# Two-layer graph attention, grouped-query attention and a top-two expert feed-forward

A Trainium2 kernel in raw Bass, and a series of changes to it. Each change is traced through the code, then its result is given.

The kernel runs four batches through a two-layer graph attention (`gat`), a normalisation (`prep`), and a tail of grouped-query attention followed by a mixture of experts. Every compute engine walks the same `PLAN` of steps and does the work that its step tables name. Batch 1 uses a second set of graph-attention buffers, which is lent from tail tiles such as `qT`, `kT` and `prob` and from PSUM banks 0 to 2. Semaphores with absolute counts order the engines, among them `full` and `free` per tail bank, `z_free`, `t_free` and `o_free` per graph-attention bank, and `setup_done` for the tables that DVE prepares. Several loaded constants first rest in tiles that later steps overwrite, for example `qkw` and `causal_in` in `hid`.

## The kernel

This version passes the check below. Parts that the changes do not touch are left out, as marked.

~~~python
import concourse.bass as bass
from concourse import mybir
from contextlib import ExitStack
import math
import numpy as np
F32 = mybir.dt.float32
I32 = mybir.dt.int32
BF16 = mybir.dt.bfloat16
ALU = mybir.AluOpType
ACT = mybir.ActivationFunctionType
AX = mybir.AxisListType
P = 128
B, N, D = 4, 256, 256
T = N // P
KT = D // P
F_IN = 64
H, FO = 8, 32
FE = FO + 1
NP = 3
KZ = NP * 2 * H
HQ, HKV, HD = 16, 4, 128
G = HQ // HKV
E, I = 8, 176
EI = E * I
JT = EI // P
NU = 2 * T * 2
QU = (HQ + HKV) // G * T
LN_EPS, RMS_EPS = 1e-5, 1e-6
SCALE = float(HD) ** -0.5
MASKED = -1e30
MAGIC = 0x5F3759DF
C_ID = 0
C_PICK = C_ID + P
C_ONE = C_PICK + H
C_SELF = C_ONE + H
C_NEIGH = C_SELF + 1
C_TRI = C_NEIGH + 1
C_KEPT = C_TRI + E * E
C_COS = C_KEPT
C_SIN = C_COS + T * HD
C_CAUSAL = C_SIN + T * HD
C_END = C_CAUSAL + P
def constants():
    c = np.zeros((P, C_END), np.float32)
    c[:, C_ID:C_ID + P] = np.eye(P)
    c[:, C_CAUSAL:C_CAUSAL + P] = np.where(np.arange(P)[None, :] > np.arange(P)[:, None], MASKED, 0.0)
    freqs = (np.float32(1.0) / np.float32(1e6) ** (np.arange(0, HD, 2, dtype=np.float32) / np.float32(HD))).astype(np.float32)
    angle = np.outer(np.arange(N, dtype=np.float32), freqs).astype(np.float32)
    cos, sin = np.cos(angle), np.sin(angle)
    for t in range(T):
        rows = slice(t * P, (t + 1) * P)
        c[:, C_COS + t * HD:C_COS + (t + 1) * HD] = np.concatenate([cos[rows], cos[rows]], 1)
        c[:, C_SIN + t * HD:C_SIN + (t + 1) * HD] = np.concatenate([-sin[rows], sin[rows]], 1)
    for p in range(NP):
        for h in range(H):
            self_row, neigh_row = p * 2 * H + h, p * 2 * H + H + h
            c[neigh_row, C_PICK + h] = 1.0
            c[self_row, C_ONE + h] = 1.0
            c[self_row, C_SELF] = 1.0
            c[neigh_row, C_NEIGH] = 1.0
    for e in range(E):
        c[:, C_TRI + e * E:C_TRI + e * E + e] = 1.0
    spread = np.tile(np.repeat(np.eye(E, dtype=np.float32), I, axis=1), (NP, 1))
    return c, spread
N_B, N_P = 64, 36
STEPS = 48
SET, SEQ, XS = (0, 1, 0, 0), (0, 0, 1, 2), 3
BEHIND = 2
TERMS_AT = (1, 22)
PARTS_AT = (2, 24)
PAIRS_AT = (3, 26)
UNIT_AT = ((5, 6, 7, 8, 9, 10, 11, 12), (28, 29, 30, 31, 32, 33, 34, 35))
SCORE_LAG, TRANS_LAG, PV_LAG = 1, 4, 5
ELU_LAG = 1
MASK_AT = (2, 3, 4)
OUT_AT = 20
LN2_AT = (44, 44, 46)
HN_AT = 47
QKV_AT = (1, 2, 3, 4, 5, 6, 7, 8, 9, 10, 11, 11)
TURN_AT = (6, 7, 8, 9, 10, 11, 11, 12, 13, 14)
SCORE_AT = (10, 11, 12, 13, 14, 15, 16, 17, 18, 19, 20, 21)
SUM_AT = (12, 13, 14, 15, 15, 16, 17, 18, 19, 20, 21, 22)
PROBT_AT = (14, 15, 16, 17, 18, 19, 20, 21, 21, 22, 23, 24)
AV_AT = (15, 17, 18, 20, 21, 22, 23, 25)
OPROJ_AT = (24, 25, 26, 27, 28, 29, 30, 31)
NORM2_AT = ((27, 29), (31, 32))
H2T_AT = (31, 34)
GATE_AT = (35,)
HALF_AT = (32, 33, 34, 34)
UPDOWN_AT = (36, 37, 38, 38, 39, 40, 40, 41, 42, 43, 44)
MIXING = ((0, 0, 0), (0, 1, 3), (3, 4, 6), (6, 7, 9), (9, 10, 12), (12, 13, 15), (15, 16, 16)) + ((16, 16, 16),) * (JT - 7)
MIXT_AT = (41, 41)
MIX_AT = (42, 42, 43, 43, 44, 45)
DOWN_AT = (44, 45, 46, 47)
O_PARTS = len(OPROJ_AT) // T
KINDS = (("qkv", QKV_AT), ("turn", TURN_AT), ("score", SCORE_AT), ("probT", PROBT_AT), ("av", AV_AT),
         ("oproj", OPROJ_AT[::O_PARTS]), ("h2T", H2T_AT), ("gate", GATE_AT), ("updown", HALF_AT + UPDOWN_AT[len(HALF_AT):]),
         ("mixT", MIXT_AT), ("mix", MIX_AT), ("down", DOWN_AT[:T]))
assert all(SUM_AT[n] > SCORE_AT[n] and PROBT_AT[n] > SUM_AT[n] for n in range(3 * HKV))
assert all(AV_AT[2 * g] > PROBT_AT[3 * g] and AV_AT[2 * g + 1] > PROBT_AT[3 * g + 2] for g in range(HKV))
assert all(MIX_AT[p] >= UPDOWN_AT[min(2 * p + 1, JT - 1)] for p in range(len(MIX_AT)))
assert MIXT_AT[0] > UPDOWN_AT[6]
def work(s):
    return [(kind, n) for kind, steps in KINDS for n, at in enumerate(steps) if at == s]
def use(s):
    w = [x for x in work(s) if x[0] not in ("oproj", "down", "updown")]
    w += [("updown", n) for n, at in enumerate(UPDOWN_AT) if at == s]
    w += [("oproj", n) for n, at in enumerate(OPROJ_AT[O_PARTS - 1::O_PARTS]) if at == s]
    w += [("down", n) for n, at in enumerate(DOWN_AT[-T:]) if at == s]
    return w
def units(l, a):
    return [k for k, at in enumerate(UNIT_AT[l]) if at == a]
def done(l, t):
    return UNIT_AT[l][NU // T * (t + 1) - 1] + PV_LAG
def summed(s):
    return [n for n, at in enumerate(SUM_AT) if at == s]
SLOW = [("score", n) for n in range(3 * HKV)] + [("updown", n) for n in range(JT) if n not in (2, 3)] + [("qkv", n) for n in range(5)]
SLOW_BANKS, QUICK_BANKS = 2, 3
BANKS = SLOW_BANKS + QUICK_BANKS
PLAN = []
# ... lines 121 to 127 left out
ORDER = [w for s in range(STEPS) for w in work(s)]
PLACE, FILLS = {}, {}
# ... lines 130 to 136 left out
def block_program(nc, x, ctxT, w0, w1, gat_rows, norm_cols, qk_rows, wqkv, wo, wgate, wgu, wd, consts, spread, out):
    ctx = ExitStack()
    with ctx:
        def sb(name, shape, dt=F32):
            return ctx.enter_context(nc.sbuf_tensor(name, shape, dt))
        def pb(name, shape, dt=F32):
            return ctx.enter_context(nc.psum_tensor(name, shape, dt))
        def sem(name):
            return ctx.enter_context(nc.semaphore(name))
# ... lines 146 to 176 left out
        hid = sb("hid", [P, T, D])
        hT = sb("hT", [P, KT, N])
        angles = x1[2][:, :, :].rearrange("p t d -> p (t d)")
        qkw, causal_in = hid[:, 0, :], hid[:, 1, 0:P]
        qT = sb("qT", [P, HQ, N])
        kT = sb("kT", [P, HKV, N])
        v_sb = sb("v_sb", [P, T, HKV * HD])
        prob = sb("prob", [P, 5, 2 * N])
        pT0 = sb("pT0", [P, G, P])
        pT1 = sb("pT1", [P, T, G, P])
        def spare_of(tile, at, size):
            return tile.rearrange("p a n -> p (a n)")[:, at:at + size]
        def lent(tile, at, shape):
            dims = dict(zip("abcd", shape))
            names = " ".join(dims)
            return spare_of(tile, at, math.prod(shape)).rearrange(f"p ({names}) -> p {names}", **dims)
        q_, k_, v_, e_, p1_ = qT[:, :, :], kT[:, :, :], v_sb[:, :, :], prob[:, :, :], pT1[:, :, :, :].rearrange("p m h q -> p (m h) q")
        p0_ = pT0[:, :, :]
        xin = [sb("xin", [P, T, D])[:, :, :], lent(k_, 0, (T, D))]
        cin = [sb("cin", [F_IN, N])[:, :], spare_of(p1_, 0, N)[0:F_IN, :]]
        maskv = [sb("maskv", [P, T, N])[:, :, :], lent(q_, 0, (T, N))]
        feat = [sb("feat", [P, T, H, FE])[:, :, :, :], lent(p1_, N, (T, H, FE))]
        partsT = [sb("partsT", [KZ, N], BF16)[:, :], spare_of(p0_, 0, N // 2)[0:KZ, :].bitcast(BF16)]
        pair_l = [sb("pair_l", [KZ, N], BF16)[:, :], spare_of(p0_, N // 2, N // 2)[0:KZ, :].bitcast(BF16)]
        pair_r = [sb("pair_r", [KZ, H, N], BF16)[:, :, :],
                  spare_of(v_, 0, H * N // 2)[0:KZ, :].bitcast(BF16).rearrange("p (h m) -> p h m", h=H)]
        zs = [sb("zs", [P, 2, 2 * N])[:, :, :], lent(q_, 512, (2, 2 * N))]
        lr = [sb("lr", [P, 2, 2 * N])[:, :, :], lent(q_, 1536, (2, 2 * N))]
        tt = [sb("tt", [P, 3, 2, N])[:, :, :, :], lent(q_, 2560, (3, 2, N))]
        gpT = [sb("gpT", [P, 3, 2, T, P])[:, :, :, :, :],
               lent(e_, 0, (3, 2, T * P)).rearrange("p a h (m i) -> p a h m i", m=T)]
        go = [rows[:, 2 * D:4 * D].rearrange("p (t d) -> p t d", t=T), lent(e_, 1536, (T, D))]
        gex = [sb("gex", [P, T, D])[:, :, :], lent(e_, 2048, (T, D))]
        gT = [sb("gT", [P, KT, N])[:, :, :], lent(k_, 512, (KT, N))]
        wprod = gex[0][:, 0, :]
        early = sb("early", [P, 6, G * HD])[:, :, :]
        raw, sq = early[:, 0:3, :], early[:, 3:6, :]
        m1 = sb("m1", [P, 4, G * HD])
        m2 = sb("m2", [P, 4, G * HD])
        hn = m2[:, 0, :].rearrange("p (t d) -> p t d", t=T)
        ssq = sb("ssq", [P, QU * G])
        rms = sb("rms", [P, QU * G])
        rms_a = sb("rms_a", [P, QU * G])
        h2_v = sb("h2_v", [P, T])
        h2_m = sb("h2_m", [P, T])
        h2_y = sb("h2_y", [P, T])
        h2_a = sb("h2_a", [P, T])
        smx = sb("smx", [P, 3 * HKV, G])
        sneg = sb("sneg", [P, 3 * HKV, G])
        ssum = sb("ssum", [P, 3 * HKV, G])
        srcp = sb("srcp", [P, 3 * HKV, G])
        oT = qT
        late = m1[:, :, :].rearrange("p a (t d) -> p a t d", t=T)
        hid2, osum, h2n = late[:, 0], late[:, 1], late[:, 2]
        ss2 = sb("ss2", [P, T])
# ... lines 232 to 242 left out
        ga = spare[:, 0:N]
        ah = early.rearrange("p a c -> p (a c)")[:, 0:JT * N].rearrange("p (j n) -> p j n", j=JT)
        yo = rows[:, 0:T * D].rearrange("p (t d) -> p t d", t=T)
        spread_in = ah[0:NP * E, :, :].rearrange("p j n -> p (j n)")[:, 0:EI]
        zb0, tb0, ob0 = pb("zb", [P, 512]), pb("tb", [P, 512]), pb("ob", [P, 512])
        bank = [pb(f"bank{k}", [P, 512]) for k in range(BANKS)]
        zb, tb, ob = [zb0, bank[0]], [tb0, bank[1]], [ob0, bank[2]]
        in_cst, in_w0, in_gat = sem("in_cst"), sem("in_w0"), sem("in_gat")
        in_qkv, in_o, in_gu, in_d = sem("in_qkv"), sem("in_o"), sem("in_gu"), sem("in_d")
        out_free = sem("out_free")
# ... lines 253 to 255 left out
        def two(name):
            return [sem(f"{name}{i}") for i in range(2)]
# ... lines 258 to 274 left out
        def z_value(b, l, n):
            return b * 2 * (NU + 1) + l * (NU + 1) + n + 1
        def t_value(b, l, n):
            return b * 2 * (NU + 3) + l * (NU + 3) + n + 1
        def prep_value(b):
            return t_value(b, 1, NU + 2) if b < 3 else t_value(3, 0, 0)
        def unit(b, l, k):
            return b * 2 * NU + l * NU + k
        def rq(g, t, h, n=1):
            at = (2 + 2 * g + t) * G + h
            return rms[:, at:at + n]
        def filled(eng, b, w):
            k, i = PLACE[w]
            eng.wait_ge(full[k], b * FILLS[k] + i + 1)
        def emptied(eng, b, w):
            k, i = PLACE[w]
            eng.wait_ge(free[k], b * FILLS[k] + i + 2)
        def emptied_all(eng, b, ws):
            last = {}
            for w in ws:
                last[PLACE[w][0]] = w
            for w in last.values():
                emptied(eng, b, w)
        def bank_of(w):
            return bank[PLACE[w][0]]
        def full_of(w):
            return full[PLACE[w][0]]
        def free_of(w):
            return free[PLACE[w][0]]
        @block.sync
        def _(sp):
            def load_inputs(b):
                i, q = SET[b], SEQ[b]
                if q:
                    sp.wait_ge(c_used[i], q)
                sp.dma_start(cin[i], ctxT[b]).then_inc(in_c[i], 16)
                if q:
                    sp.wait_ge(x_used[i], q)
                sp.dma_start(xin[i], x[b].rearrange("(t p) d -> p t d", p=P)).then_inc(in_x[i], 16)
            def store(b):
                for t in range(T):
                    sp.wait_ge(y_ready, b * T + t + 1)
                    sp.dma_start(out[b][t * P:(t + 1) * P, :], yo[:, t, :]).then_inc(out_free, 16)
            sp.dma_start(w0x[:, 0:D], w0).then_inc(in_w0, 16)
            sp.dma_start(rows[:, 0:2 * D], gat_rows[:, 0:2 * D]).then_inc(in_w0, 16)
            sp.dma_start(cst[:, :], consts[:, 0:C_KEPT]).then_inc(in_cst, 16)
            load_inputs(0)
            load_inputs(1)
            sp.dma_start(rows[:, 2 * D:6 * D], gat_rows[:, 2 * D:6 * D]).then_inc(in_gat, 16)
            sp.dma_start(w1x[:, :, 0:D], w1.rearrange("(k p) n -> p k n", p=P)).then_inc(in_gat, 16)
            sp.dma_start(spread_in, spread).then_inc(in_gat, 16)
            sp.dma_start(cols[:, :], norm_cols).then_inc(in_gat, 16)
            sp.dma_start(qkw, qk_rows).then_inc(in_gat, 16)
            sp.dma_start(angles, consts[:, C_COS:C_CAUSAL]).then_inc(in_gat, 16)
            sp.dma_start(causal_in, consts[:, C_CAUSAL:C_END]).then_inc(in_gat, 16)
            sp.dma_start(wqkv_sb[:, :, :], wqkv.rearrange("(k p) n -> p k n", p=P)).then_inc(in_qkv, 16)
            sp.dma_start(wo_sb[:, :, :], wo.rearrange("(h p) n -> p h n", p=P)).then_inc(in_o, 16)
            sp.dma_start(wgate_sb[:, :, :], wgate.rearrange("(k p) n -> p k n", p=P)).then_inc(in_gu, 16)
            for m in range(2):
                sp.dma_start(wgu_sb[:, m, :, :], wgu[m].rearrange("(k p) n -> p k n", p=P)).then_inc(in_gu, 16)
            sp.dma_start(wd_sb[:, :, :], wd.rearrange("(j p) n -> p j n", p=P)).then_inc(in_d, 16)
            for b in range(2, B):
                load_inputs(b)
            for b in range(B):
                store(b)
            sp.wait_ge(out_free, 16 * T * (B + 1))
        @block.tensor
        def _(pe):
            def gat(b, a):
                i, q = SET[b], SEQ[b]
                for l in range(2):
                    operands = [(cin[i], w0x)] if l == 0 else [(gT[i][:, k, :], w1x[:, k, :]) for k in range(KT)]
                    if a == TERMS_AT[l]:
                        if l == 0:
                            pe.wait_ge(in_c[i], (q + 1) * 16)
                        else:
                            pe.wait_ge(t_free[i], t_value(q, 0, NU + 2) + 1)
                            pe.nop(nofuse=True)
                        pe.wait_ge(t_free[i], t_value(q, l, 0))
                        for t in range(T):
# ... lines 355 to 357 left out
                        mm.then_inc(t_full[i], 1)
                    if a == PARTS_AT[l]:
                        pe.wait_ge(parts_ready[i], q * 2 + l + 1)
                        pe.wait_ge(t_free[i], t_value(q, l, 1))
# ... lines 362 to 408 left out
            def prep(b, a):
                if a == HN_AT:
                    pe.wait_ge(hn_ready, b + 1)
                    pe.wait_ge(t_free[0], prep_value(b))
                    for k in range(KT):
                        for t in range(T):
                            mm = pe.transpose(tb0[:, (k * T + t) * P:(k * T + t + 1) * P], hn[:, t, k * P:(k + 1) * P], ident)
                    mm.then_inc(t_full[0], 1)
            def experts_in(n, c0, c1):
                ps = bank_of(("updown", n))
                for m in range(2):
                    for k in range(KT):
                        mm = pe.matmul(ps[:, m * N + c0:m * N + c1], wgu_sb[:, m, k, n * P:(n + 1) * P], tokT[:, k, c0:c1],
                                       start=(k == 0), stop=(k == KT - 1))
                return mm
            def fill(b, w):
# ... lines 425 to 454 left out
                if kind == "mix":
                    emptied_all(pe, b, [("mixT", t) for t in range(T)])
                if kind == "down":
                    emptied_all(pe, b, [("mix", p) for p in range(3)])
                if kind in ("score", "av", "oproj", "gate", "updown", "mix", "down"):
                    pe.nop(nofuse=True)
                pe.wait_ge(free[bk], b * FILLS[bk] + turn + 1)
                if kind == "qkv":
                    c, t = (HKV, n) if n < 2 else (HKV + 1, n - 2) if n < 4 else divmod(n - 4, 2)
                    for k in range(KT):
                        mm = pe.matmul(ps[:, :], hT[:, k, t * P:(t + 1) * P], wqkv_sb[:, k, c * G * HD:(c + 1) * G * HD],
                                       start=(k == 0), stop=(k == KT - 1))
                elif kind == "turn":
                    for h in range(G):
                        src, dst = (slice(h * HD, (h + 1) * HD)), ps[:, h * P:(h + 1) * P]
                        if n < T:
                            mm = pe.transpose(dst, m1[:, n % 4, src], ident)
                        else:
                            pe.matmul(dst, m1[:, n % 4, src], ident, is_transpose=True, start=True, stop=False)
                            mm = pe.matmul(dst, m2[:, n % 4, src], ident, is_transpose=True, start=False, stop=True)
                elif kind == "score":
                    nk = P * (t + 1)
                    heads = range(G) if t == 0 else range(2 * (j - 1), 2 * (j - 1) + 2)
                    for i, h in enumerate(heads):
                        pe.matmul(ps[:, i * nk:(i + 1) * nk], qT[:, G * g + h, t * P:(t + 1) * P], kT[:, g, 0:nk],
                                  start=True, stop=False)
                        mm = pe.matmul(ps[:, (i + 1) * nk - P:(i + 1) * nk], identb[:, :], causal[:, :], start=False, stop=True)
                elif kind == "probT":
                    g, j = divmod(n, 3)
                    if j == 0:
                        for h in range(G):
                            mm = pe.transpose(ps[:, h * P:(h + 1) * P], prob[:, n % 5, h * P:(h + 1) * P], ident)
                    else:
                        for m in range(T):
                            for h in range(2):
                                mm = pe.transpose(ps[:, (m * 2 + h) * P:(m * 2 + h + 1) * P],
                                                  prob[:, n % 5, h * N + m * P:h * N + (m + 1) * P], ident)
                elif kind == "av":
                    if t == 0:
                        mm = pe.matmul(ps[:, :], v_sb[:, 0, g * HD:(g + 1) * HD], pT0[:, :, :].rearrange("p h q -> p (h q)"),
                                       start=True, stop=True)
                    else:
                        for m in range(T):
                            mm = pe.matmul(ps[:, :], v_sb[:, m, g * HD:(g + 1) * HD],
                                           pT1[:, m, :, :].rearrange("p h q -> p (h q)"), start=(m == 0), stop=(m == T - 1))
                elif kind == "h2T":
                    for k in range(KT):
                        mm = pe.transpose(ps[:, k * P:(k + 1) * P], h2n[:, n, k * P:(k + 1) * P], ident)
                elif kind == "gate":
                    for t in range(T):
                        for k in range(KT):
                            mm = pe.matmul(ps[:, t * E:(t + 1) * E], tokT[:, k, t * P:(t + 1) * P], wgate_sb[:, k, :],
                                           start=(k == 0), stop=(k == KT - 1))
                elif kind == "updown":
                    mm = experts_in(n, 0, P if n < len(HALF_AT) else N)
                elif kind == "mixT":
                    mm = pe.transpose(ps[0:NP * E, 0:P // 2].bitcast(BF16), mixp[:, n, :, :].rearrange("p a e -> p (a e)"), identb[:, :])
                elif kind == "mix":
                    for i, j in enumerate(range(2 * n, min(2 * n + 2, JT))):
                        mm = pe.matmul(ps[:, i * N:(i + 1) * N], expert_rows[:, j * P:(j + 1) * P], mixT[:, :], start=True, stop=True)
                if kind not in ("oproj", "down") and not (kind == "updown" and n < len(HALF_AT)):
                    mm.then_inc(full[bk], 1)
            def product(w, t, lhs, rhs, k0, k1, end):
                for k in range(k0, k1):
                    mm = pe.matmul(bank_of(w)[:, 0:D], lhs[:, k, t * P:(t + 1) * P], rhs[:, k, :], start=(k == 0), stop=(k == end - 1))
                if k1 == end:
                    mm.then_inc(full_of(w), 1)
            def long_products(b, s):
                for n in [n for n, at in enumerate(OPROJ_AT) if at == s]:
                    t, part = divmod(n, O_PARTS)
                    product(("oproj", t), t, oT, wo_sb, part * HQ // O_PARTS, (part + 1) * HQ // O_PARTS, HQ)
                for n in [n for n, at in enumerate(UPDOWN_AT[:len(HALF_AT)]) if at == s]:
                    emptied(pe, b, ("h2T", T - 1))
                    pe.nop(nofuse=True)
                    experts_in(n, P, N).then_inc(full_of(("updown", n)), 1)
                for n in [n for n, at in enumerate(DOWN_AT) if at == s]:
                    part, t = divmod(n, T)
                    if t == 0 and part == 1:
                        emptied_all(pe, b, [("mix", p) for p in range(3, (JT + 1) // 2)])
                    product(("down", t), t, ah, wd_sb, *((0, 6), (6, JT))[part], JT)
            pe.wait_ge(in_cst, 16)
            pe.wait_ge(setup_done, 1)
            for what, b, s in PLAN:
                if what == "gat":
                    if b == 0 and s == TERMS_AT[1]:
                        pe.wait_ge(setup_done, 2)
                    gat(b, s)
                elif what == "prep":
                    prep(b, s)
                else:
                    if b == 0 and s == 0:
                        pe.wait_ge(setup_done, 3)
                        pe.wait_ge(in_qkv, 16)
                        pe.wait_ge(in_o, 16)
                        pe.wait_ge(in_gu, 48)
                        pe.wait_ge(in_d, 16)
                        pe.wait_ge(z_free[1], z_value(0, 1, NU) + 1)
                        pe.wait_ge(t_free[1], t_value(0, 1, NU + 1) + 1)
                        pe.wait_ge(o_free[1], 2 * T + 1)
                    for w in work(s):
                        fill(b, w)
                    long_products(b, s)
        @block.scalar
        def _(act):
            def gat(b, a):
                i, q = SET[b], SEQ[b]
                for l in range(2):
                    if a == PARTS_AT[l]:
                        act.wait_ge(z_full[i], z_value(q, l, 0))
                        act.activation(feat[i][:, :, :, 0:FO], zb[i][:, :].rearrange("p (t h o) -> p t h o", t=T, h=H), ACT.Copy)\
                           .then_inc(z_free[i], 1)
                    if a == PAIRS_AT[l]:
                        act.wait_ge(pair_l_ready[i], q * 2 + l + 1)
                        for h in range(H // 2):
                            ins = act.activation(pair_r[i][:, h, :], partsT[i][:, :], ACT.Identity, bias=cst[0:KZ, C_ONE + h:C_ONE + h + 1],
                                                 scale=cst[0:KZ, C_PICK + h:C_PICK + h + 1])
                            if h % 2:
                                ins.then_inc(pair_r0_ready[i], 1)
                    for k in units(l, a):
                        act.wait_ge(z_full[i], z_value(q, l, k + 1))
                        act.wait_ge(lrelu_done[i], unit(q, l, k) + 1)
                        act.activation(zs[i][:, k % 2, :], zb[i][:, :], ACT.Copy, scale=-1.0).then_inc(z_free[i], 1)
                    for k in units(l, a - TRANS_LAG):
                        act.wait_ge(t_full[i], t_value(q, l, k + 2))
                        if k >= 3:
                            act.wait_ge(pv_done[i], unit(q, l, k) - 2)
                        act.activation(gpT[i][:, k % 3, :, :, :].rearrange("p h m i -> p (h m i)"), tb[i][:, :], ACT.Exp).then_inc(t_free[i], 1)
                    for t in range(T):
                        if a == done(l, t) + ELU_LAG:
                            act.wait_ge(gout_ready[i], q * 2 * T + l * T + t + 1)
                            act.activation(gex[i][:, t, :], go[i][:, t, :], ACT.Exp).then_inc(gexp_ready[i], 1)
            def empty(b, w):
                kind, n = w
# ... lines 588 to 598 left out
                elif kind == "turn":
# ... lines 600 to 602 left out
                    else:
                        g, t = divmod(n - 2, 2)
                        dst = qT[:, G * g:G * g + G, t * P:(t + 1) * P]
                    act.activation(dst, ps[:, :].rearrange("p (h q) -> p h q", h=G), ACT.Copy).then_inc(free_of(w), 1)
                elif kind == "score":
                    g, j = divmod(n, 3)
# ... lines 609 to 632 left out
            for what, b, s in PLAN:
                if what == "gat":
                    gat(b, s)
                elif what == "tail":
                    if b == 0 and s == 0:
                        act.wait_ge(setup_done, 3)
                    for w in use(s):
                        empty(b, w)
        @block.gpsimd
        def _(pool):
            links, links_a = [0], [0]
            def link(b, ins):
                links[0] += 1
                ins.then_inc(pool_b, 1)
                pool.wait_ge(pool_b, links[0])
            def link_a(b, ins):
                links_a[0] += 1
                ins.then_inc(pool_a, 1)
                pool.wait_ge(pool_a, links_a[0])
            def newton(link, b, y, a, v):
                link(b, pool.tensor_tensor(a, y, y, ALU.mult))
                link(b, pool.tensor_tensor(a, a, v, ALU.mult))
                pool.nop(nofuse=True)
                link(b, pool.tensor_scalar(a, a, -0.5, 1.5, ALU.mult, ALU.add))
                link(b, pool.tensor_tensor(y, y, a, ALU.mult))
            def gat(b, a):
                i, q = SET[b], SEQ[b]
                for l in range(2):
                    if a == PAIRS_AT[l]:
                        pool.wait_ge(pair_l_ready[i], q * 2 + l + 1)
                        pool.nop(nofuse=True)
                        for h in range(H // 2, H):
                            ins = pool.tensor_scalar(pair_r[i][:, h, :], partsT[i][:, :], cst[0:KZ, C_PICK + h:C_PICK + h + 1],
                                                     cst[0:KZ, C_ONE + h:C_ONE + h + 1], ALU.mult, ALU.add)
                            if h % 2:
                                ins.then_inc(pair_r1_ready[i], 1)
                    for k in units(l, a - SCORE_LAG):
                        pool.wait_ge(score_ready[i], unit(q, l, k) + 1)
                        pool.nop(nofuse=True)
                        for h in range(2):
                            ins = pool.tensor_scalar(tt[i][:, k % 3, h, :], tt[i][:, k % 3, h, :], -1.0, gmn[i][:, k % 3, h:h + 1],
                                                     ALU.mult, ALU.add)
                        ins.then_inc(shifted[i], 1)
            def prep(b, a):
                if a == LN2_AT[1]:
                    pool.wait_ge(ln_seed, b + 1)
                    pool.nop(nofuse=True)
                    for _ in range(3):
                        newton(link_a, b, ln_y[:, :], ln_a[:, :], ln_v[:, :])
                    pool.sem_inc(ln_ready, 1)
                    for t in range(T):
                        ins = pool.tensor_scalar(hid[:, t, :], x1[b % XS][:, t, :], ln_mv[:, t, 0:1], ln_y[:, t:t + 1],
                                                 ALU.subtract, ALU.mult)
                    ins.then_inc(hid_ready, 1)
# ... lines 687 to 697 left out
            def part(b, w):
# ... lines 699 to 713 left out
                elif kind == "oproj":
                    pool.wait_ge(hid2_ready, b * T + n + 1)
                    pool.tensor_tensor(osum[:, n, :], x1[b % XS][:, n, :], hid2[:, n, :], ALU.add).then_inc(osum_ready, 1)
            def normalise(b, s):
                for n in summed(s):
                    nh, nk = (G, P) if n % 3 == 0 else (2, N)
                    pool.wait_ge(srcp_ready, b * 3 * HKV + n + 1)
                    pool.nop(nofuse=True)
                    for i in range(nh):
                        part_ = prob[:, n % 5, i * nk:(i + 1) * nk]
                        ins = pool.tensor_scalar(part_, part_, srcp[:, n, i:i + 1], 1.0, ALU.mult, ALU.mult)
                    ins.then_inc(prob_ready, 1)
            pool.wait_ge(setup_done, 1)
            for what, b, s in PLAN:
                if what == "gat":
# ... lines 729 to 731 left out
                else:
                    if b == 0 and s == 0:
                        pool.wait_ge(setup_done, 3)
                    for w in use(s):
                        part(b, w)
                    normalise(b, s)
        @block.vector
        def _(dve):
            count = [0, 0]
            mixed = [0]
            def link_a(b, ins):
                count[0] += 1
                ins.then_inc(dve_a, 1)
                dve.wait_ge(dve_a, count[0])
            def link_b(b, ins):
                count[1] += 1
                ins.then_inc(dve_b, 1)
                dve.wait_ge(dve_b, count[1])
            def mark_b(ins):
                count[1] += 1
                ins.then_inc(dve_b, 1)
                return count[1]
            def first_guess(link, b, y, a, v):
                link(b, dve.tensor_scalar(a.bitcast(I32), v.bitcast(I32), 1, None, ALU.logical_shift_right))
                link(b, dve.tensor_scalar(y.bitcast(I32), a.bitcast(I32), -1, MAGIC, ALU.mult, ALU.add))
            def newton(link, b, y, a, v):
                link(b, dve.scalar_tensor_tensor(a, y, -0.5, y, ALU.mult, ALU.mult))
                link(b, dve.tensor_tensor(a, a, v, ALU.mult))
                link(b, dve.scalar_tensor_tensor(y, a, 1.5, y, ALU.add, ALU.mult))
            def moments(b, to, of):
                dve.nop(nofuse=True)
                for t in range(T):
                    ins = dve.bn_aggr(to[:, t, :], of[:, t, :])
                link_a(b, ins)
            def gat(b, a):
# ... lines 767 to 783 left out
                for l in range(2):
# ... lines 785 to 792 left out
                    if a == PARTS_AT[l]:
# ... lines 794 to 796 left out
                        dve.tensor_scalar(pair_l[i][:, :], partsT[i][:, :], cst[0:KZ, C_SELF:C_SELF + 1], cst[0:KZ, C_NEIGH:C_NEIGH + 1],
                                          ALU.mult, ALU.add).then_inc(pair_l_ready[i], 1)
                    if l == 0 and a == PAIRS_AT[0] + 1:
                        dve.wait_ge(z_full[i], z_value(q, 0, 0))
# ... lines 801 to 845 left out
            def prep(b, a):
                if a == LN2_AT[0]:
                    moments(b, ln_mv, x1_stats[b % XS])
                    link_a(b, dve.tensor_scalar(ln_v[:, 0:T], ln_mv[:, :, 1], LN_EPS, None, ALU.add))
                    link_a(b, dve.scalar_tensor_tensor(ln_v[:, T:2 * T], ln_v[:, 0:T], RMS_EPS, ln_mv[:, :, 1], ALU.mult, ALU.add))
                    first_guess(link_a, b, ln_y[:, :], ln_a[:, :], ln_v[:, :])
                    dve.sem_inc(ln_seed, 1)
                if a == LN2_AT[2]:
                    dve.wait_ge(ln_ready, b + 1)
                    dve.nop(nofuse=True)
                    for t in range(T):
                        ins = dve.tensor_scalar(hn[:, t, :], x1[b % XS][:, t, :], ln_mv[:, t, 0:1], ln_y[:, T + t:T + t + 1],
                                                ALU.subtract, ALU.mult)
                    ins.then_inc(hn_ready, 1)
                if a == HN_AT:
                    dve.wait_ge(t_full[0], prep_value(b))
                    for k in range(KT):
                        ins = dve.tensor_scalar(hT[:, k, :], tb0[:, k * N:(k + 1) * N], cols[:, k:k + 1], None, ALU.mult)
                    ins.then_inc(t_free[0], 1)
            def part(b, w):
                kind, n = w
                ps = bank_of(w)
                if kind == "qkv" and n not in (2, 3):
# ... lines 869 to 879 left out
                    if u in (1, 5, 9):
# ... lines 881 to 884 left out
                        link_b(b, dve.tensor_scalar(a.bitcast(I32), v.bitcast(I32), 1, None, ALU.logical_shift_right))
                        dve.tensor_scalar(y.bitcast(I32), a.bitcast(I32), -1, MAGIC, ALU.mult, ALU.add).then_inc(seed_ready, 1)
                elif kind == "qkv" and n == 3:
                    dve.wait_ge(m2_ready, b * QU + 5)
# ... lines 889 to 920 left out
                elif kind == "oproj":
                    filled(dve, b, w)
                    if n == 0:
                        dve.wait_ge(hid_ready, b + 1)
                        dve.nop(nofuse=True)
                    dve.tensor_tensor(hid2[:, n, :], ps[:, 0:D], hid[:, n, :], ALU.add).then_inc(free_of(w), 1)
                    emptied(dve, b, w)
                    dve.tensor_tensor_reduce(h2n[:, n, :], hid2[:, n, :], hid2[:, n, :], 1.0, 0.0, ALU.mult, ALU.add, ss2[:, n:n + 1])\
# ... lines 929 to 965 left out
                elif kind == "down":
                    filled(dve, b, w)
                    dve.wait_ge(osum_ready, b * T + n + 1)
                    dve.wait_ge(out_free, (b + 1) * 16 * T)
                    dve.tensor_tensor(yo[:, n, :], osum[:, n, :], ps[:, 0:D], ALU.add).then_inc(free_of(w), 1)
                    emptied(dve, b, w)
                    dve.sem_inc(y_ready, 1)
            def reciprocals(b, s):
                for n in summed(s):
                    nh = G if n % 3 == 0 else 2
                    emptied(dve, b, ("score", n))
                    dve.reciprocal(srcp[:, n, 0:nh], ssum[:, n, 0:nh]).then_inc(srcp_ready, 1)
# ... lines 978 to 989 left out
            def mixing(b, i):
# ... lines 991 to 996 left out
                else:
                    dve.wait_ge(dve_b, mixed[0])
                dve.nop(nofuse=True)
                if i in (0, 8):
                    ins = dve.tensor_reduce(lmx[:, :], lex[:, :, :], AX.X, ALU.add)
                elif i in (1, 10):
                    ins = dve.reciprocal(lmx[:, :], lmx[:, :])
                elif i in (2, 11):
                    ins = dve.tensor_tensor(lex[:, :, :], lex[:, :, :], sums, ALU.mult)
                elif i == 3:
                    dve.tensor_tensor(cmp1, other, mine, ALU.is_gt)
                    ins = dve.tensor_tensor(cmp2, other, mine, ALU.is_ge)
                elif i == 4:
                    ins = dve.tensor_tensor(cmp2, cmp2, tri, ALU.mult)
                elif i == 5:
                    ins = dve.tensor_tensor(cmp1, cmp1, cmp2, ALU.max)
                elif i == 6:
                    ins = dve.tensor_reduce(rank[:, :, :], cmp1, AX.X, ALU.add)
                elif i == 7:
                    ins = dve.scalar_tensor_tensor(lex[:, :, :], rank[:, :, :], 2.0, lex[:, :, :], ALU.is_lt, ALU.mult)
                elif i == 9:
                    ins = dve.tensor_scalar(lmx[:, :], lmx[:, :], 1e-9, None, ALU.add)
                elif i == 12:
                    ins = dve.tensor_copy(mixp[:, :, 0, :], lex[:, :, :])
                elif i == 13:
                    ins = dve.tensor_tensor(rank[:, :, :], lex[:, :, :], mixp[:, :, 0, :], ALU.subtract)
                elif i == 14:
                    ins = dve.tensor_copy(mixp[:, :, 1, :], rank[:, :, :])
                elif i == 15:
                    dve.tensor_tensor(mixp[:, :, 2, :], rank[:, :, :], mixp[:, :, 1, :], ALU.subtract).then_inc(mix_ready, 1)
                    return
                mixed[0] = mark_b(ins)
            n_setup = [0]
            def link(ins):
                n_setup[0] += 1
                ins.then_inc(setup_v, 1)
                dve.wait_ge(setup_v, n_setup[0])
            def apply_terms(l):
                for k in range(1 if l == 0 else KT):
                    wx = w0x[:, :] if l == 0 else w1x[:, k, :]
                    np_ = F_IN if l == 0 else P
                    for v in range(2):
                        link(dve.tensor_tensor(wprod[0:np_, :], wx[:, 0:D], rows[0:np_, (2 * l + v) * D:(2 * l + v + 1) * D], ALU.mult))
                        link(dve.tensor_reduce(wx[:, D + v * H:D + (v + 1) * H], wprod[0:np_, :].rearrange("p (h o) -> p h o", h=H),
                                               AX.X, ALU.add))
            def rope_tables():
                for m in range(2):
                    for t in range(T):
                        w_ = qkw[:, m * HD:(m + 1) * HD]
                        link(dve.tensor_tensor(rope_c[:, m, t, :], angles[:, t * HD:(t + 1) * HD], w_, ALU.mult))
                        for c in range(2):
                            half = slice(c * HD // 2, (c + 1) * HD // 2)
                            sines = angles[:, (T + t) * HD + c * HD // 2:(T + t) * HD + (c + 1) * HD // 2]
                            other = qkw[:, m * HD + (1 - c) * HD // 2:m * HD + (2 - c) * HD // 2]
                            link(dve.tensor_tensor(rope_s[:, m, t, half], sines, other, ALU.mult))
            dve.wait_ge(in_w0, 32)
            apply_terms(0)
            dve.wait_ge(in_cst, 16)
            link(dve.tensor_copy(identb[:, :], ident))
            for i in range(2):
                for t in range(T):
                    link(dve.memset(feat[i][:, t, :, FO:FE], 1.0))
                dve.sem_inc(z_free[i], 1)
                dve.sem_inc(t_free[i], 1)
                dve.sem_inc(o_free[i], 1)
                dve.sem_inc(lrelu_done[i], 2)
            dve.sem_inc(m1_ready, 3)
            dve.sem_inc(m2_ready, 3)
            dve.sem_inc(out_free, 16 * T)
            for k in range(BANKS):
                dve.sem_inc(free[k], 1)
            dve.sem_inc(setup_done, 1)
            for what, b, s in PLAN:
                if what == "gat":
                    gat(b, s)
                    if b == 0 and s == PARTS_AT[0]:
                        dve.wait_ge(in_gat, 112)
                        apply_terms(1)
                        dve.sem_inc(setup_done, 1)
                    if b == 0 and s == PARTS_AT[1]:
                        rope_tables()
                        link(dve.tensor_copy(causal[:, :], causal_in))
                        link(dve.tensor_copy(expert_rows[:, :], spread_in))
                        dve.sem_inc(setup_done, 1)
                elif what == "prep":
                    prep(b, s)
                else:
                    for w in use(s):
                        part(b, w)
                    second_norm(b, s)
                    reciprocals(b, s)
            assert count[1] == B * N_B, count
def kernel(**inputs):
    import numpy as _np
    import concourse.bacc as _bacc
    from concourse import mybir as _mybir
    from concourse.bass_utils import run_bass_kernel_spmd as _run
    i = {k: _np.asarray(v) for k, v in inputs.items()}
    g = {k[len("L0_xattn_"):]: v for k, v in i.items() if k.startswith("L0_xattn_")}
    f = {k[len("L0_ffn_"):]: v for k, v in i.items() if k.startswith("L0_ffn_")}
    def on_rows(*vectors):
        return _np.concatenate([_np.broadcast_to(v.reshape(1, -1), (P, v.size)) for v in vectors], 1)
    arrays = {
        "x": i["x"],
        "ctxT": i["ctx_512"].transpose(0, 2, 1),
        "w0": g["W0"].transpose(1, 0, 2).reshape(F_IN, D),
        "w1": g["W1"].transpose(1, 0, 2).reshape(D, D),
        "gat_rows": on_rows(g["a_self0"], g["a_neigh0"], g["a_self1"], g["a_neigh1"], g["b0"], g["b1"]),
        "norm_cols": _np.concatenate([f["attn_norm_w"].reshape(KT, P).T, f["ffn_norm_w"].reshape(KT, P).T], 1),
        "qk_rows": on_rows(f["q_norm_w"], f["k_norm_w"]),
        "wqkv": _np.concatenate([f["q_w"], f["k_w"], f["v_w"]], 0).T,
# ... lines 1108 to 1116 left out
    args = [nc.dram_tensor(k, v.shape, _mybir.dt.from_np(v.dtype), kind="ExternalInput").ap() for k, v in arrays.items()]
    args.append(nc.dram_tensor("out_dram", (B, N, D), _mybir.dt.float32, kind="ExternalOutput").ap())
# ... lines 1119 to 1122 left out
~~~

## The check

Each version is built for the chip and then run in the instruction-level simulator with its race detector on. The run must end, and the outputs must be finite and agree with the reference within bounds. A version can fail by a data race (a PSUM bank conflict among them), a semaphore race, a deadlock, NaN or inf, wrong values, a read of memory that it has not written, or a refusal by the build. The simulator fills memory that was never written with NaN and refuses most reads of bytes that still belong to an earlier tile.

## Change 1, to the kernel above

~~~diff
--- before.py
+++ after.py
@@ -65,7 +65,10 @@
 N_B, N_P = 64, 36
 STEPS = 48
 SET, SEQ, XS = (0, 1, 0, 0), (0, 0, 1, 2), 3
-BEHIND = 2
+BEHIND = 6
+TERMS1_AT, ROPE_AT = (14, 15), (43, 44, 45)
+WAKE = {2: 3, 4: 2, 6: 3, 7: 3, 8: 14, 25: 3, 26: 3, 27: 3, 28: 4, 29: 4, 30: 10, 47: 10}
+WAKE.update({s: 1 for s in tuple(range(9, 25)) + tuple(range(31, 47))})
 TERMS_AT = (1, 22)
 PARTS_AT = (2, 24)
 PAIRS_AT = (3, 26)
@@ -208,10 +211,10 @@
         go = [rows[:, 2 * D:4 * D].rearrange("p (t d) -> p t d", t=T), lent(e_, 1536, (T, D))]
         gex = [sb("gex", [P, T, D])[:, :, :], lent(e_, 2048, (T, D))]
         gT = [sb("gT", [P, KT, N])[:, :, :], lent(k_, 512, (KT, N))]
-        wprod = gex[0][:, 0, :]
         early = sb("early", [P, 6, G * HD])[:, :, :]
         raw, sq = early[:, 0:3, :], early[:, 3:6, :]
         m1 = sb("m1", [P, 4, G * HD])
+        wprod, rows1 = m1[:, 0, 0:D], early[:, 4, :]
         m2 = sb("m2", [P, 4, G * HD])
         hn = m2[:, 0, :].rearrange("p (t d) -> p t d", t=T)
         ssq = sb("ssq", [P, QU * G])
@@ -320,7 +323,8 @@
             sp.dma_start(cst[:, :], consts[:, 0:C_KEPT]).then_inc(in_cst, 16)
             load_inputs(0)
             load_inputs(1)
-            sp.dma_start(rows[:, 2 * D:6 * D], gat_rows[:, 2 * D:6 * D]).then_inc(in_gat, 16)
+            sp.dma_start(rows1, gat_rows[:, 2 * D:4 * D]).then_inc(in_gat, 16)
+            sp.dma_start(rows[:, 4 * D:6 * D], gat_rows[:, 4 * D:6 * D]).then_inc(in_gat, 16)
             sp.dma_start(w1x[:, :, 0:D], w1.rearrange("(k p) n -> p k n", p=P)).then_inc(in_gat, 16)
             sp.dma_start(spread_in, spread).then_inc(in_gat, 16)
             sp.dma_start(cols[:, :], norm_cols).then_inc(in_gat, 16)
@@ -532,6 +536,9 @@
                     if t == 0 and part == 1:
                         emptied_all(pe, b, [("mix", p) for p in range(3, (JT + 1) // 2)])
                     product(("down", t), t, ah, wd_sb, *((0, 6), (6, JT))[part], JT)
+            def keep_clock(n):
+                for _ in range(n):
+                    pe.matmul(bank[BANKS - 1][:, :], identb[:, :], identb[:, :].unsqueeze(1).broadcast_to([P, 4, P]), start=True, stop=True)
             pe.wait_ge(in_cst, 16)
             pe.wait_ge(setup_done, 1)
             for what, b, s in PLAN:
@@ -541,6 +548,8 @@
                     gat(b, s)
                 elif what == "prep":
                     prep(b, s)
+                    if b == 0:
+                        keep_clock(WAKE.get(s, 0))
                 else:
                     if b == 0 and s == 0:
                         pe.wait_ge(setup_done, 3)
@@ -1031,26 +1040,38 @@
                 n_setup[0] += 1
                 ins.then_inc(setup_v, 1)
                 dve.wait_ge(setup_v, n_setup[0])
-            def apply_terms(l):
-                for k in range(1 if l == 0 else KT):
-                    wx = w0x[:, :] if l == 0 else w1x[:, k, :]
-                    np_ = F_IN if l == 0 else P
-                    for v in range(2):
-                        link(dve.tensor_tensor(wprod[0:np_, :], wx[:, 0:D], rows[0:np_, (2 * l + v) * D:(2 * l + v + 1) * D], ALU.mult))
-                        link(dve.tensor_reduce(wx[:, D + v * H:D + (v + 1) * H], wprod[0:np_, :].rearrange("p (h o) -> p h o", h=H),
-                                               AX.X, ALU.add))
-            def rope_tables():
-                for m in range(2):
-                    for t in range(T):
-                        w_ = qkw[:, m * HD:(m + 1) * HD]
-                        link(dve.tensor_tensor(rope_c[:, m, t, :], angles[:, t * HD:(t + 1) * HD], w_, ALU.mult))
-                        for c in range(2):
-                            half = slice(c * HD // 2, (c + 1) * HD // 2)
-                            sines = angles[:, (T + t) * HD + c * HD // 2:(T + t) * HD + (c + 1) * HD // 2]
-                            other = qkw[:, m * HD + (1 - c) * HD // 2:m * HD + (2 - c) * HD // 2]
-                            link(dve.tensor_tensor(rope_s[:, m, t, half], sines, other, ALU.mult))
+            def apply_terms(l, k):
+                wx = w0x[:, :] if l == 0 else w1x[:, k, :]
+                np_ = F_IN if l == 0 else P
+                for v in range(2):
+                    row = rows[0:np_, v * D:(v + 1) * D] if l == 0 else rows1[:, v * D:(v + 1) * D]
+                    link(dve.tensor_tensor(wprod[0:np_, :], wx[:, 0:D], row, ALU.mult))
+                    link(dve.tensor_reduce(wx[:, D + v * H:D + (v + 1) * H], wprod[0:np_, :].rearrange("p (h o) -> p h o", h=H),
+                                           AX.X, ALU.add))
+            def rope_tables(m):
+                for t in range(T):
+                    w_ = qkw[:, m * HD:(m + 1) * HD]
+                    link(dve.tensor_tensor(rope_c[:, m, t, :], angles[:, t * HD:(t + 1) * HD], w_, ALU.mult))
+                    for c in range(2):
+                        half = slice(c * HD // 2, (c + 1) * HD // 2)
+                        sines = angles[:, (T + t) * HD + c * HD // 2:(T + t) * HD + (c + 1) * HD // 2]
+                        other = qkw[:, m * HD + (1 - c) * HD // 2:m * HD + (2 - c) * HD // 2]
+                        link(dve.tensor_tensor(rope_s[:, m, t, half], sines, other, ALU.mult))
+            def setup(s):
+                if s == UNIT_AT[0][-1]:
+                    dve.wait_ge(in_gat, 128)
+                if s in TERMS1_AT:
+                    apply_terms(1, TERMS1_AT.index(s))
+                if s == TERMS1_AT[1]:
+                    dve.sem_inc(setup_done, 1)
+                if s in ROPE_AT[:2]:
+                    rope_tables(ROPE_AT.index(s))
+                if s == ROPE_AT[2]:
+                    link(dve.tensor_copy(causal[:, :], causal_in))
+                    link(dve.tensor_copy(expert_rows[:, :], spread_in))
+                    dve.sem_inc(setup_done, 1)
             dve.wait_ge(in_w0, 32)
-            apply_terms(0)
+            apply_terms(0, 0)
             dve.wait_ge(in_cst, 16)
             link(dve.tensor_copy(identb[:, :], ident))
             for i in range(2):
@@ -1069,15 +1090,8 @@
             for what, b, s in PLAN:
                 if what == "gat":
                     gat(b, s)
-                    if b == 0 and s == PARTS_AT[0]:
-                        dve.wait_ge(in_gat, 112)
-                        apply_terms(1)
-                        dve.sem_inc(setup_done, 1)
-                    if b == 0 and s == PARTS_AT[1]:
-                        rope_tables()
-                        link(dve.tensor_copy(causal[:, :], causal_in))
-                        link(dve.tensor_copy(expert_rows[:, :], spread_in))
-                        dve.sem_inc(setup_done, 1)
+                    if b == 0:
+                        setup(s)
                 elif what == "prep":
                     prep(b, s)
                 else:
~~~

The change spreads the layer-1 and rope setup over later steps, loads layer-1 rows into `rows1`, moves `wprod` into `m1`, raises `BEHIND` and adds `keep_clock` matmuls. Two things are to be checked: whether `rows1` and `wprod` share no bytes with live data while `apply_terms` uses them, and whether `qkw` and `causal_in` keep their loaded values in `hid` until `setup` has read them.

`rows1` is `early[:, 4, :]`, columns 2048 to 2560 of `early`, while `spread_in` takes columns 0 to 1408. `wprod` is `m1[:, 0, 0:D]`, and `m1` carries tail data. PE starts the tail only after `pe.wait_ge(setup_done, 3)`, and the third increment comes at step 45, behind `apply_terms` at steps 14 and 15. This place holds.

`causal_in` is `hid[:, 1, 0:P]`, and DVE copies it to `causal` at `ROPE_AT[2]`, step 45. One step earlier, at `LN2_AT[0]` = 44, DVE's `prep` for batch 0 issues `dve.sem_inc(ln_seed, 1)`. That satisfies Pool's `pool.wait_ge(ln_seed, b + 1)`, which asks for 1.

From there to its writes of `hid[:, t, :]` Pool waits only on its own `pool_a`, inside the Newton rounds. The write for `t` = 1 covers the bytes of `causal_in`. The copy follows the seed in DVE's stream, and its `setup_v` increment is awaited in `link` by DVE itself. Pool's wait for `setup_done` 3 stands in the tail branch, after these writes. The write of `hid` and the read of `causal_in` are unordered, which is a data race.

Verdict: it fails with a data race.

Result: the version failed with a data race.

~~~text
RaceCondition: Single-core race (core 0)
WRITE(hid) without proper synchronization with prior op READ(hid) which is DVE instruction #301, but this WRITE is only synchronized with DVE instructions through #300.
Prior Instruction I-6494 : DVE TensorCopy out=[dt.bfloat16@causal_set:[[128, 128], [1, 128]]] in=[dt.float32@hid_set+256:[[512, 128], [1, 128]]]  update:S[setup_v]++1
Current Instruction I-4958 :  PL TensorScalarPtr out=[dt.float32@hid_set+256:[[512, 128], [1, 256]]] in=[dt.float32@x1_0_set+256:[[512, 128], [1, 256]], dt.float32@ln_mv_set+2:[[4, 128], [1, 1]], dt.float32@ln_y_set+1:[[4, 128], [1, 1]]] op0=AluOpType.subtract reverse0=False op1=AluOpType.mult reverse1=False apply_transpose=False is_tensor_scalar_addr=False is_scalar_tensor_tensor=False is_tensor_tensor_scan=False negate_second_output=False  update:S[hid_ready]++1
~~~

## Change 2, to the kernel above

This one passes the check and is taken as given; some later changes start from it.

~~~diff
--- before.py
+++ after.py
@@ -65,7 +65,10 @@
 N_B, N_P = 64, 36
 STEPS = 48
 SET, SEQ, XS = (0, 1, 0, 0), (0, 0, 1, 2), 3
-BEHIND = 2
+BEHIND = 6
+TERMS1_AT, ROPE_AT = (14, 15), (43, 44, 45)
+WAKE = {2: 3, 4: 2, 6: 3, 7: 3, 8: 14, 25: 3, 26: 3, 27: 3, 28: 4, 29: 4, 30: 10, 47: 10}
+WAKE.update({s: 1 for s in tuple(range(9, 25)) + tuple(range(31, 47))})
 TERMS_AT = (1, 22)
 PARTS_AT = (2, 24)
 PAIRS_AT = (3, 26)
@@ -208,10 +211,10 @@
         go = [rows[:, 2 * D:4 * D].rearrange("p (t d) -> p t d", t=T), lent(e_, 1536, (T, D))]
         gex = [sb("gex", [P, T, D])[:, :, :], lent(e_, 2048, (T, D))]
         gT = [sb("gT", [P, KT, N])[:, :, :], lent(k_, 512, (KT, N))]
-        wprod = gex[0][:, 0, :]
         early = sb("early", [P, 6, G * HD])[:, :, :]
         raw, sq = early[:, 0:3, :], early[:, 3:6, :]
         m1 = sb("m1", [P, 4, G * HD])
+        wprod, rows1 = m1[:, 0, 0:D], early[:, 4, :]
         m2 = sb("m2", [P, 4, G * HD])
         hn = m2[:, 0, :].rearrange("p (t d) -> p t d", t=T)
         ssq = sb("ssq", [P, QU * G])
@@ -532,6 +535,9 @@
                     if t == 0 and part == 1:
                         emptied_all(pe, b, [("mix", p) for p in range(3, (JT + 1) // 2)])
                     product(("down", t), t, ah, wd_sb, *((0, 6), (6, JT))[part], JT)
+            def keep_clock(n):
+                for _ in range(n):
+                    pe.matmul(bank[BANKS - 1][:, :], identb[:, :], identb[:, :].unsqueeze(1).broadcast_to([P, 4, P]), start=True, stop=True)
             pe.wait_ge(in_cst, 16)
             pe.wait_ge(setup_done, 1)
             for what, b, s in PLAN:
@@ -541,6 +547,8 @@
                     gat(b, s)
                 elif what == "prep":
                     prep(b, s)
+                    if b == 0:
+                        keep_clock(WAKE.get(s, 0))
                 else:
                     if b == 0 and s == 0:
                         pe.wait_ge(setup_done, 3)
~~~

## Change 3, on top of change 2

~~~diff
--- before.py
+++ after.py
@@ -65,10 +65,10 @@
 N_B, N_P = 64, 36
 STEPS = 48
 SET, SEQ, XS = (0, 1, 0, 0), (0, 0, 1, 2), 3
-BEHIND = 6
-TERMS1_AT, ROPE_AT = (14, 15), (43, 44, 45)
-WAKE = {2: 3, 4: 2, 6: 3, 7: 3, 8: 14, 25: 3, 26: 3, 27: 3, 28: 4, 29: 4, 30: 10, 47: 10}
-WAKE.update({s: 1 for s in tuple(range(9, 25)) + tuple(range(31, 47))})
+BEHIND = 2
+TERMS1_AT, ROPE_AT = (15, 16), (39, 40, 41)
+WAKE = {2: 3, 7: 4, 8: 14, 19: 3, 20: 3, 21: 3, 22: 3, 23: 3, 24: 3, 25: 3, 26: 3, 27: 3, 28: 3, 30: 4, 31: 14, 43: 20}
+WAKE.update({s: 2 for s in tuple(range(9, 19)) + tuple(range(32, 43))})
 TERMS_AT = (1, 22)
 PARTS_AT = (2, 24)
 PAIRS_AT = (3, 26)
@@ -323,7 +323,8 @@
             sp.dma_start(cst[:, :], consts[:, 0:C_KEPT]).then_inc(in_cst, 16)
             load_inputs(0)
             load_inputs(1)
-            sp.dma_start(rows[:, 2 * D:6 * D], gat_rows[:, 2 * D:6 * D]).then_inc(in_gat, 16)
+            sp.dma_start(rows1, gat_rows[:, 2 * D:4 * D]).then_inc(in_gat, 16)
+            sp.dma_start(rows[:, 4 * D:6 * D], gat_rows[:, 4 * D:6 * D]).then_inc(in_gat, 16)
             sp.dma_start(w1x[:, :, 0:D], w1.rearrange("(k p) n -> p k n", p=P)).then_inc(in_gat, 16)
             sp.dma_start(spread_in, spread).then_inc(in_gat, 16)
             sp.dma_start(cols[:, :], norm_cols).then_inc(in_gat, 16)
@@ -1039,26 +1040,38 @@
                 n_setup[0] += 1
                 ins.then_inc(setup_v, 1)
                 dve.wait_ge(setup_v, n_setup[0])
-            def apply_terms(l):
-                for k in range(1 if l == 0 else KT):
-                    wx = w0x[:, :] if l == 0 else w1x[:, k, :]
-                    np_ = F_IN if l == 0 else P
-                    for v in range(2):
-                        link(dve.tensor_tensor(wprod[0:np_, :], wx[:, 0:D], rows[0:np_, (2 * l + v) * D:(2 * l + v + 1) * D], ALU.mult))
-                        link(dve.tensor_reduce(wx[:, D + v * H:D + (v + 1) * H], wprod[0:np_, :].rearrange("p (h o) -> p h o", h=H),
-                                               AX.X, ALU.add))
-            def rope_tables():
-                for m in range(2):
-                    for t in range(T):
-                        w_ = qkw[:, m * HD:(m + 1) * HD]
-                        link(dve.tensor_tensor(rope_c[:, m, t, :], angles[:, t * HD:(t + 1) * HD], w_, ALU.mult))
-                        for c in range(2):
-                            half = slice(c * HD // 2, (c + 1) * HD // 2)
-                            sines = angles[:, (T + t) * HD + c * HD // 2:(T + t) * HD + (c + 1) * HD // 2]
-                            other = qkw[:, m * HD + (1 - c) * HD // 2:m * HD + (2 - c) * HD // 2]
-                            link(dve.tensor_tensor(rope_s[:, m, t, half], sines, other, ALU.mult))
+            def apply_terms(l, k):
+                wx = w0x[:, :] if l == 0 else w1x[:, k, :]
+                np_ = F_IN if l == 0 else P
+                for v in range(2):
+                    row = rows[0:np_, v * D:(v + 1) * D] if l == 0 else rows1[:, v * D:(v + 1) * D]
+                    link(dve.tensor_tensor(wprod[0:np_, :], wx[:, 0:D], row, ALU.mult))
+                    link(dve.tensor_reduce(wx[:, D + v * H:D + (v + 1) * H], wprod[0:np_, :].rearrange("p (h o) -> p h o", h=H),
+                                           AX.X, ALU.add))
+            def rope_tables(m):
+                for t in range(T):
+                    w_ = qkw[:, m * HD:(m + 1) * HD]
+                    link(dve.tensor_tensor(rope_c[:, m, t, :], angles[:, t * HD:(t + 1) * HD], w_, ALU.mult))
+                    for c in range(2):
+                        half = slice(c * HD // 2, (c + 1) * HD // 2)
+                        sines = angles[:, (T + t) * HD + c * HD // 2:(T + t) * HD + (c + 1) * HD // 2]
+                        other = qkw[:, m * HD + (1 - c) * HD // 2:m * HD + (2 - c) * HD // 2]
+                        link(dve.tensor_tensor(rope_s[:, m, t, half], sines, other, ALU.mult))
+            def setup(s):
+                if s == TERMS1_AT[0]:
+                    dve.wait_ge(in_gat, 128)
+                if s in TERMS1_AT:
+                    apply_terms(1, TERMS1_AT.index(s))
+                if s == TERMS1_AT[1]:
+                    dve.sem_inc(setup_done, 1)
+                if s in ROPE_AT[:2]:
+                    rope_tables(ROPE_AT.index(s))
+                if s == ROPE_AT[2]:
+                    link(dve.tensor_copy(causal[:, :], causal_in))
+                    link(dve.tensor_copy(expert_rows[:, :], spread_in))
+                    dve.sem_inc(setup_done, 1)
             dve.wait_ge(in_w0, 32)
-            apply_terms(0)
+            apply_terms(0, 0)
             dve.wait_ge(in_cst, 16)
             link(dve.tensor_copy(identb[:, :], ident))
             for i in range(2):
@@ -1077,15 +1090,8 @@
             for what, b, s in PLAN:
                 if what == "gat":
                     gat(b, s)
-                    if b == 0 and s == PARTS_AT[0]:
-                        dve.wait_ge(in_gat, 112)
-                        apply_terms(1)
-                        dve.sem_inc(setup_done, 1)
-                    if b == 0 and s == PARTS_AT[1]:
-                        rope_tables()
-                        link(dve.tensor_copy(causal[:, :], causal_in))
-                        link(dve.tensor_copy(expert_rows[:, :], spread_in))
-                        dve.sem_inc(setup_done, 1)
+                    if b == 0:
+                        setup(s)
                 elif what == "prep":
                     prep(b, s)
                 else:
~~~

The change returns `BEHIND` to 2, retunes `WAKE`, loads the layer-1 rows into `rows1`, and splits the layer-1 and rope setup over steps 15, 16 and 39 to 41. Two things are to be checked: whether `qkw`, `causal_in` and `angles` stay unwritten until `setup` has read them, and whether `rows1` and `spread_in` occupy separate parts of `early` and are covered by the `in_gat` wait.

`qkw` and `causal_in` lie in `hid`, which Pool rewrites in `prep` after the seed of `LN2_AT[0]` = 44; `setup` reads them at steps 39, 40 and 41. `angles` is `x1[2]`, the slot of batch 2, which reuses set 0 after batch 0. `rows1` takes columns 2048 to 2560 of `early` and `spread_in` takes 0 to 1408. Eight loads give `in_gat` 8 × 16 = 128, and the wait for 128 precedes the layer-1 `apply_terms`. Both places hold.

The same semaphore also covers `rows[:, 4 * D:6 * D]`, the second load on it, which holds `b0` and `b1`. In the version it starts from, DVE waited on `in_gat` at `PARTS_AT[0]` = 2. Now the wait stands at `TERMS1_AT[0]` = 15.

Layer 0's first output tile is complete at `done(0, 0)` = `UNIT_AT[0][3]` + `PV_LAG` = 8 + 5 = 13. ACT exponentiates `go[0][:, 0, :]` at step 14, and the bias must be in it by then. So `b0` is read from `rows` at step 13 or 14, ahead of the wait at 15. The waits that DVE makes before its steps, `in_w0` and `in_cst`, cover other loads. The read races with its DMA.

Verdict: it fails with a data race.

Result: the version failed with a data race.

~~~text
RaceCondition: Single-core race (core 0)
READ(rows) without proper synchronization with prior op WRITE(rows) that updates in_gat to 32, but this READ only waited on in_gat >= 0. The prior op is SDMA packets on HWDGE queue of SP (qSPDynamicHW) engines 0,1,2,3,4,5,6,7,8,9,10,11,12,13,14,15 (#8 on engine 0).
Prior Instruction I-60 :  SP DMACopy out=[dt.float32@rows_set+1024:[[1536, 128], [1, 512]]] in=[dt.float32@gat_rows_dram_set+1024:[[1536, 128], [1, 512]]] queue=qSPDynamicHW mode=Copy oob_is_err=True cce_op=AluOpType.bypass single_packet=False ant_dge_precooked=True  update:S[in_gat]+=16
[cut]
~~~

## Change 4, on top of change 2

~~~diff
--- before.py
+++ after.py
@@ -66,7 +66,7 @@
 STEPS = 48
 SET, SEQ, XS = (0, 1, 0, 0), (0, 0, 1, 2), 3
 BEHIND = 6
-TERMS1_AT, ROPE_AT = (14, 15), (43, 44, 45)
+TERMS1_AT, ROPE_AT = (14, 15), (25, 26, 27)
 WAKE = {2: 3, 4: 2, 6: 3, 7: 3, 8: 14, 25: 3, 26: 3, 27: 3, 28: 4, 29: 4, 30: 10, 47: 10}
 WAKE.update({s: 1 for s in tuple(range(9, 25)) + tuple(range(31, 47))})
 TERMS_AT = (1, 22)
@@ -211,6 +211,7 @@
         go = [rows[:, 2 * D:4 * D].rearrange("p (t d) -> p t d", t=T), lent(e_, 1536, (T, D))]
         gex = [sb("gex", [P, T, D])[:, :, :], lent(e_, 2048, (T, D))]
         gT = [sb("gT", [P, KT, N])[:, :, :], lent(k_, 512, (KT, N))]
+        wprod = gex[0][:, 0, :]
         early = sb("early", [P, 6, G * HD])[:, :, :]
         raw, sq = early[:, 0:3, :], early[:, 3:6, :]
         m1 = sb("m1", [P, 4, G * HD])
@@ -323,7 +324,8 @@
             sp.dma_start(cst[:, :], consts[:, 0:C_KEPT]).then_inc(in_cst, 16)
             load_inputs(0)
             load_inputs(1)
-            sp.dma_start(rows[:, 2 * D:6 * D], gat_rows[:, 2 * D:6 * D]).then_inc(in_gat, 16)
+            sp.dma_start(rows1, gat_rows[:, 2 * D:4 * D]).then_inc(in_gat, 16)
+            sp.dma_start(rows[:, 4 * D:6 * D], gat_rows[:, 4 * D:6 * D]).then_inc(in_gat, 16)
             sp.dma_start(w1x[:, :, 0:D], w1.rearrange("(k p) n -> p k n", p=P)).then_inc(in_gat, 16)
             sp.dma_start(spread_in, spread).then_inc(in_gat, 16)
             sp.dma_start(cols[:, :], norm_cols).then_inc(in_gat, 16)
@@ -1039,26 +1041,38 @@
                 n_setup[0] += 1
                 ins.then_inc(setup_v, 1)
                 dve.wait_ge(setup_v, n_setup[0])
-            def apply_terms(l):
-                for k in range(1 if l == 0 else KT):
-                    wx = w0x[:, :] if l == 0 else w1x[:, k, :]
-                    np_ = F_IN if l == 0 else P
-                    for v in range(2):
-                        link(dve.tensor_tensor(wprod[0:np_, :], wx[:, 0:D], rows[0:np_, (2 * l + v) * D:(2 * l + v + 1) * D], ALU.mult))
-                        link(dve.tensor_reduce(wx[:, D + v * H:D + (v + 1) * H], wprod[0:np_, :].rearrange("p (h o) -> p h o", h=H),
-                                               AX.X, ALU.add))
-            def rope_tables():
-                for m in range(2):
-                    for t in range(T):
-                        w_ = qkw[:, m * HD:(m + 1) * HD]
-                        link(dve.tensor_tensor(rope_c[:, m, t, :], angles[:, t * HD:(t + 1) * HD], w_, ALU.mult))
-                        for c in range(2):
-                            half = slice(c * HD // 2, (c + 1) * HD // 2)
-                            sines = angles[:, (T + t) * HD + c * HD // 2:(T + t) * HD + (c + 1) * HD // 2]
-                            other = qkw[:, m * HD + (1 - c) * HD // 2:m * HD + (2 - c) * HD // 2]
-                            link(dve.tensor_tensor(rope_s[:, m, t, half], sines, other, ALU.mult))
+            def apply_terms(l, k):
+                wx = w0x[:, :] if l == 0 else w1x[:, k, :]
+                np_ = F_IN if l == 0 else P
+                for v in range(2):
+                    row = rows[0:np_, v * D:(v + 1) * D] if l == 0 else rows1[:, v * D:(v + 1) * D]
+                    link(dve.tensor_tensor(wprod[0:np_, :], wx[:, 0:D], row, ALU.mult))
+                    link(dve.tensor_reduce(wx[:, D + v * H:D + (v + 1) * H], wprod[0:np_, :].rearrange("p (h o) -> p h o", h=H),
+                                           AX.X, ALU.add))
+            def rope_tables(m):
+                for t in range(T):
+                    w_ = qkw[:, m * HD:(m + 1) * HD]
+                    link(dve.tensor_tensor(rope_c[:, m, t, :], angles[:, t * HD:(t + 1) * HD], w_, ALU.mult))
+                    for c in range(2):
+                        half = slice(c * HD // 2, (c + 1) * HD // 2)
+                        sines = angles[:, (T + t) * HD + c * HD // 2:(T + t) * HD + (c + 1) * HD // 2]
+                        other = qkw[:, m * HD + (1 - c) * HD // 2:m * HD + (2 - c) * HD // 2]
+                        link(dve.tensor_tensor(rope_s[:, m, t, half], sines, other, ALU.mult))
+            def setup(s):
+                if s == UNIT_AT[0][-1]:
+                    dve.wait_ge(in_gat, 128)
+                if s in TERMS1_AT:
+                    apply_terms(1, TERMS1_AT.index(s))
+                if s == TERMS1_AT[1]:
+                    dve.sem_inc(setup_done, 1)
+                if s in ROPE_AT[:2]:
+                    rope_tables(ROPE_AT.index(s))
+                if s == ROPE_AT[2]:
+                    link(dve.tensor_copy(causal[:, :], causal_in))
+                    link(dve.tensor_copy(expert_rows[:, :], spread_in))
+                    dve.sem_inc(setup_done, 1)
             dve.wait_ge(in_w0, 32)
-            apply_terms(0)
+            apply_terms(0, 0)
             dve.wait_ge(in_cst, 16)
             link(dve.tensor_copy(identb[:, :], ident))
             for i in range(2):
@@ -1077,15 +1091,8 @@
             for what, b, s in PLAN:
                 if what == "gat":
                     gat(b, s)
-                    if b == 0 and s == PARTS_AT[0]:
-                        dve.wait_ge(in_gat, 112)
-                        apply_terms(1)
-                        dve.sem_inc(setup_done, 1)
-                    if b == 0 and s == PARTS_AT[1]:
-                        rope_tables()
-                        link(dve.tensor_copy(causal[:, :], causal_in))
-                        link(dve.tensor_copy(expert_rows[:, :], spread_in))
-                        dve.sem_inc(setup_done, 1)
+                    if b == 0:
+                        setup(s)
                 elif what == "prep":
                     prep(b, s)
                 else:
~~~

The change loads the layer-1 rows into `rows1`, splits the layer-1 and rope setup over steps 14, 15 and 25 to 27, and adds a second `wprod` assignment. Two things are to be checked: whether the `wprod` that `apply_terms` uses holds nothing live at the steps in `TERMS1_AT`, and whether the `in_gat` wait covers every load that `setup` reads.

The added line binds `wprod` to `gex[0][:, 0, :]`, but the line `wprod, rows1 = m1[:, 0, 0:D], early[:, 4, :]` stands below it and binds the name again. `apply_terms` is called later, so its scratch is `m1`. At steps 14 and 15 of batch 0 `m1` carries nothing, because PE begins the tail only after `pe.wait_ge(setup_done, 3)` and the third increment is made at step 27. The scratch is free.

Eight loads name `in_gat`: `rows1`, `rows[:, 4 * D:6 * D]`, `w1x`, `spread_in`, `cols`, `qkw`, `angles` and `causal_in`, giving 8 × 16 = 128. DVE waits for 128 at `UNIT_AT[0][-1]` = 12, ahead of the reads at 14, 15, 25, 26 and 27, and ahead of the first layer-0 output at `done(0, 0)` = 13, whose bias lies in `rows`.

The loaded bytes also last long enough. `rows1` starts at column 2048 of `early`, past the 1408 columns of `spread_in`. Pool rewrites `hid` only after the seed at step 44, behind the last read at 27. `angles` lies in `x1[2]`, the slot of batch 2. `setup_done` reaches 2 at step 15, before PE asks for it at `TERMS_AT[1]` = 22.

Verdict: it passes the check.

Result: the version passed the check.

## Change 5, to the kernel above

~~~diff
--- before.py
+++ after.py
@@ -467,11 +467,7 @@
                 elif kind == "turn":
                     for h in range(G):
                         src, dst = (slice(h * HD, (h + 1) * HD)), ps[:, h * P:(h + 1) * P]
-                        if n < T:
-                            mm = pe.transpose(dst, m1[:, n % 4, src], ident)
-                        else:
-                            pe.matmul(dst, m1[:, n % 4, src], ident, is_transpose=True, start=True, stop=False)
-                            mm = pe.matmul(dst, m2[:, n % 4, src], ident, is_transpose=True, start=False, stop=True)
+                        mm = pe.transpose(dst, m1[:, n % 4, src], ident)
                 elif kind == "score":
                     nk = P * (t + 1)
                     heads = range(G) if t == 0 else range(2 * (j - 1), 2 * (j - 1) + 2)
@@ -532,6 +528,9 @@
                     if t == 0 and part == 1:
                         emptied_all(pe, b, [("mix", p) for p in range(3, (JT + 1) // 2)])
                     product(("down", t), t, ah, wd_sb, *((0, 6), (6, JT))[part], JT)
+            def keep_clock(n):
+                for _ in range(n):
+                    pe.matmul(bank[BANKS - 1][:, :], identb[:, :], identb[:, :].unsqueeze(1).broadcast_to([P, 4, P]), start=True, stop=True)
             pe.wait_ge(in_cst, 16)
             pe.wait_ge(setup_done, 1)
             for what, b, s in PLAN:
~~~

The change makes every `turn` a plain transpose of `m1`, removing the accumulating `m2` transpose for `n >= T`, and defines `keep_clock` without a call. Two things are to be checked: whether `m1` alone holds the complete rotated values for each `turn` with `n >= T`, and whether reuse of the `m1` and `m2` slots stays correctly ordered now that `turn` no longer reads `m2`.

For `n >= T` the kernel above issues two matmuls into one `dst`: `m1` with `start=True, stop=False`, then `m2` with `start=False, stop=True`. What reaches PSUM is the sum of both transposes. ACT copies it to `qT` for `n` = 2 to 9, that is, all 16 query heads over both token tiles. The tables show two terms of a rotation: `rope_c` is cosine times weight, and `rope_s` is a signed sine times the weight of the other half. The diff touches no writer of `m1` or `m2`, so nothing new adds `m2` into `m1` for these turns. `qT` loses one term of the sum.

The lines that fill `m2` are left out, but either term matters: the cosine is 1 at token 0, and the sine, which is 0 there, is already sin(1) = 0.84 at the first frequency of token 1. Queries are multiplied against `kT` without their full rotation, so the scores, the softmax and the outputs change.

For slot reuse, `mm.then_inc(full[bk], 1)` still follows the last head's transpose, and removing a read of `m2` leaves no later write exposed to it. `keep_clock` is never called. The ordering holds, and the computed values are wrong.

Verdict: it gives wrong values.

Result: the version gave wrong values.

~~~text
output 0 (4, 256, 256): relative error 1.495e-01 (under 2e-2 is asked for); farthest at (3, 59, 163): -8.431812286376953 for 42.131900787353516
~~~
